# A change to a kernel

A Trainium2 kernel in raw Bass. Each change is traced through the code before it is run; then its result is given, and at the end why.

## The inputs

From the reference program:

~~~python
kernel_name = 'mk_vit_tower_cls_d1_tok_img768_r4_59e121'
~~~

The reference program's inputs, by name, type and shape:

~~~text
x: float32 [4, 3, 512, 192]
cls_tok: float32 [1, 1, 192]
L0_tok_freq_bands: float32 [6]
L0_tok_W: float32 [192, 6912]
L0_attn_norm1_w: float32 [192]
L0_attn_norm2_w: float32 [192]
L0_attn_wq: float32 [192, 512]
L0_attn_wk: float32 [192, 512]
L0_attn_wv: float32 [192, 192]
L0_attn_wo: float32 [192, 192]
L0_attn_bo: float32 [192]
L0_attn_u_param: float32 [8, 64]
L0_attn_v_param: float32 [8, 64]
L0_attn_w_pos: float32 [8, 64, 32]
L0_attn_w1: float32 [192, 384]
L0_attn_b1: float32 [384]
L0_attn_w2: float32 [384, 192]
L0_attn_b2: float32 [192]
L0_ffn_W1_w: float32 [192, 576]
L0_ffn_W1_b: float32 [576]
L0_ffn_W2_w: float32 [192, 192]
L0_ffn_W2_b: float32 [192]
L0_ffn_r_w: float32 [192, 8]
L0_ffn_r_b: float32 [8]
L0_ffn_fc_w: float32 [8, 192, 768]
L0_ffn_fc_b: float32 [8, 768]
L0_ffn_proj_w: float32 [8, 768, 192]
L0_ffn_proj_b: float32 [8, 192]
L0_ffn_ln1_w: float32 [192]
L0_ffn_ln1_b: float32 [192]
L0_ffn_ln2_w: float32 [192]
L0_ffn_ln2_b: float32 [192]
~~~

## The kernel

This version passes the check below. Parts that the changes do not touch are left out, as marked.

~~~python
from contextlib import ExitStack
import math
import numpy as np
import concourse.bass as bass
from concourse import mybir
ALU = mybir.AluOpType
ACT = mybir.ActivationFunctionType
AX = mybir.AxisListType
F32 = mybir.dt.float32
F32R = mybir.dt.float32r
BF16 = mybir.dt.bfloat16
U32 = mybir.dt.uint32
B = 4
N = 512
L = N + 1
D = 192
DC = D // 2
BANDS = 6
XK = 3 * D
PADL = L + 1
HALF = PADL // 2
WINS = 2 * B
TOK = B * PADL
TILE = 112
TILES = [(t * TILE, min(TILE, L - t * TILE)) for t in range(5)]
NT = len(TILES)
WROWS = 112
H1, DK1, DV1, NPOS = 8, 64, 24, 32
# ... lines 29 to 32 left out
VW = 32
# ... lines 34 to 36 left out
MAGIC = 12582912.0
NO_SIGN = 0x7FFFFFFF
TWO_PI = 6.283185307179586
EPS = 1e-5
BIG = 1e30
GROUPS = [(c0, 2, f) for c0 in (0, 2) for f in range(BANDS)] + [(4, 1, j) for j in range(BANDS // 2)]
UNITS = [(c0 + i, f) for c0, n, f in GROUPS for i in range(n)]
NE = len(GROUPS)
NU = len(UNITS)
class Shared:
    pass
def stand_alone(eng, passed):
    eng.sem_inc(passed, 1)
def embed_phase(nc, s):
    NF = 3
# ... lines 52 to 66 stand in the diff
    with ExitStack() as ctx:
        sb = lambda n, sh, dt=F32: ctx.enter_context(nc.sbuf_tensor(n, sh, dt))
        x = sb("x", [128, 5, N])
        w = sb("w", [128, 2 * NE, D])
        raw = s.place.rearrange("p (g j n) -> p g j n", g=NPAIR, j=2)
# ... lines 72 to 94 stand in the diff
                    if g == max(0, GROUPS.index((c - c % 2, 2 if c < 4 else 1, 0)) - 3):
                        sp.dma_start(x[:, c, :], s.d["xT"][0, c]).then_inc(x_in[c], 16)
                k0 = 2 * first_unit[g]
# ... lines 98 to 158 stand in the diff
                dve.tensor_scalar(aturn[:, r, 0:n, :].bitcast(U32), turn[:, r, 0:n, :].bitcast(U32), NO_SIGN, None,
                                  ALU.bitwise_and).then_inc(aturn_done, 1)
            def split_weights(g):
# ... lines 162 to 218 stand in the diff
                n, r = GROUPS[g][1], g % NF
# ... lines 220 to 226 stand in the diff
            def split_weights(g):
                act.wait_ge(raw_in[g], 16)
                act.copy(w_parts[:, g, :, 0, :], raw[:, g]).then_inc(w_hi, 1)
            def first_parts(b, g):
                r = g % NF
# ... lines 232 to 238 stand in the diff
                    split_weights(g)
                    first_parts(0, g)
            with act.Fori(1, B) as b:
                for g in range(NE):
# ... lines 243 to 251 stand in the diff
                    pe.wait_ge(w_in[g], 16)
                def native(j):
                    pe.wait_ge((sin_done, cos_done)[j], b * NE + g + 1)
                    k = 2 * g + j
                    for m in range(4):
                        ends = g == NE - 1 and j == 1
                        mm = pe.matmul(sums[m][:, 0:D], feat[:, r, j, 0, 128 * m:128 * m + 128], w[:, k, :],
                                       start=False, stop=ends)
                        if ends:
                            mm.then_inc(sums_done, 1)
                    return mm
                def split():
                    if first:
                        pe.wait_ge(w_lo, g + 1)
                    pe.wait_ge(hi_done, b * NPAIR + g + 1)
                    pe.wait_ge(lo_done, b * NPAIR + g + 1)
                    for j in range(2):
                        for m in range(4):
                            begins = g == j == 0
                            if begins and not first:
                                pe.wait_ge(tokens_done, b * 4 - 3 + m)
                            f = lambda part: parts[:, r, part, j, 128 * m:128 * m + 128]
                            pe.matmul(sums[m][:, 0:2 * D], f(0), w_parts[:, g, j, :, :].rearrange("p a n -> p (a n)"),
                                      start=begins, stop=False)
                            mm = pe.matmul(sums[m][:, 0:D], f(1), w_parts[:, g, j, 0, :], start=False, stop=False)
                    return mm
                if g == 0:
                    split()
                mm = native(0)
                mm = native(1)
                if n == 2 and g:
                    mm = split()
                if g < NE - 1:
                    mm.then_inc(feat_free, 1)
# ... lines 286 to 320 stand in the diff
        sem("mean_set"), sem("mean_done"), sem("centered"), sem("squared"), sem("var_done"), sem("root_done"),
        sem("inverted"), sem("set_done"), sem("spread"), sem("weighted_done"), sem("scaled_done"), sem("weight_in"), sem("spilled"))
    early_in = sem("early_in")
    kinds = (["weighted"] if weighted is not None else []) + (["scaled"] if scaled is not None else [])
    NK, NGR = len(kinds), WINS // G4
    SPREAD = 4
    with ExitStack() as ctx:
        sb = lambda n, sh, dt=F32: ctx.enter_context(nc.sbuf_tensor(f"{tag}_{n}", sh, dt))
        sq = sb("sq", [DC, 2, B, PADL])
        root = sb("root", [128, NGR, NK, HALF])
        mean_w = sb("mean_w", [DC, DC])
        one_hot = sb("one_hot", [128, G4, DC])
        bias = sb("bias", [128, NK])
        weight = sb("weight", [DC, 2])
        c_of = scaled if scaled is not None and center else src
        mean = [s.bank[i][0:DC, 0:HALF] for i in range(2)]
        var = [s.bank[2 + i][:, 0:HALF] for i in range(NGR)]
# ... lines 338 to 355 stand in the diff
            for k in range(G4):
                pool.wait_ge(set_done, k + 1)
                pool.memset(one_hot[32 * k:32 * k + 1, k, :], 1.0).then_inc(set_done, 1)
            for k, kind in enumerate(kinds):
                pool.wait_ge(set_done, G4 + k + 1)
                pool.memset(bias[:, k:k + 1], EPS * EPS if kind == "weighted" and scaled is not None else EPS).then_inc(set_done, 1)
            if weighted is not None:
                pool.wait_ge(set_done, G4 + NK + 1)
                pool.memset(weighted[DC:DC + 1, :, :, :], 1.0).then_inc(set_done, 1)
            pool.wait_ge(set_done, G4 + NK + 1 + (weighted is not None))
        @block.tensor
        def _(pe):
# ... lines 368 to 381 left out
            def hand_back(gr):
                for n in range(G4 * NK * gr, G4 * NK * gr + G4 * NK):
                    w, k = order[n]
                    pe.wait_ge(inverted, gr * NK + k + 1)
                    if n >= SPREAD:
                        done = [order[m][1] for m in range(n - SPREAD + 1)]
                        before = done[-1]
                        pe.wait_ge(weighted_done if kinds[before] == "weighted" else scaled_done, done.count(before))
# ... lines 390 to 403 left out
        def _(act):
            for gr in range(NGR):
# ... lines 406 to 411 left out
                for k, kind in enumerate(kinds):
                    act.activation(root[:, gr, k, :], var[gr], ACT.Sqrt, bias=bias[:, k:k + 1],
                                   scale=1.0 + EPS if kind == "weighted" and scaled is not None else 1.0).then_inc(root_done, 1)
        @block.vector
        def _(dve):
            def invert(gr):
                for k in range(NK):
                    dve.wait_ge(root_done, gr * NK + k + 1)
                    dve.reciprocal(root[:, gr, k, :], root[:, gr, k, :]).then_inc(inverted, 1)
            dve.memset(mean_w[:, :], 1.0 / D).then_inc(mean_set, 1)
            if center:
                for w in range(WINS):
                    dve.wait_ge(mean_done, w + 1)
                    dve.tensor_tensor(win(c_of, w), win(src, w), both(mean[w % 2]), ALU.subtract).then_inc(centered, 1)
# ... lines 426 to 428 left out
            for n, (w, k) in enumerate(order):
# ... lines 430 to 438 left out
                else:
# ... lines 440 to 443 left out
                    dve.tensor_tensor(win(scaled, w), win(c_of, w), both(rows[n % SPREAD]), ALU.mult).then_inc(scaled_done, 1)
def attention_phase(nc, s):
# ... lines 446 to 449 left out
    RT, MR, TT = 4, 5, LATE + 1
# ... lines 451 to 458 left out
    RING = s.RING
    sem = lambda n: s.sem(f"a_{n}")
    (table_set, image_in, made, hi_done, prod_free, copied_k, part1, rest1, part2, part3, stacked) = (
        sem("table_set"), sem("image_in"), sem("made"), sem("hi_done"),
        sem("prod_free"), sem("copied_k"), sem("part1"), sem("rest1"), sem("part2"), sem("part3"),
        [sem(f"stacked{i}") for i in range(2)])
    (pos_done, pos_out_a, pos_out_d, scores_done, biased, exp_done, flipped, put_a, put_d) = (
        sem("pos_done"), sem("pos_out_a"), sem("pos_out_d"), sem("scores_done"), sem("biased"), sem("exp_done"),
        sem("flipped"), sem("put_a"), sem("put_d"))
    passed = sem("passed")
    stored, bias_in = [sem(f"stored{i}") for i in range(RING)], [sem(f"bias_in{i}") for i in range(MR)]
    (total_inv, weighed, values_done, values_out, wo_done, image_done, pad_set) = (
        sem("total_inv"), sem("weighed"), sem("values_done"), sem("values_out"), sem("wo_done"), sem("image_done"),
        sem("pad_set"))
# ... lines 473 to 484 left out
    with ExitStack() as ctx:
        sb = lambda n, sh, dt=F32: ctx.enter_context(nc.sbuf_tensor(f"a_{n}", sh, dt))
        wq, wk, wv, wqpos, wo, bo = s.wq, s.wk, s.wv, s.wqpos, s.wo, s.bo
# ... lines 488 to 493 left out
        rest = sb("rest", [128, PADL])
        qpos = sb("qpos", [3 * NPOS, H1, PADL], BF16)
        pos = sb("pos", [TILE, RT, PADL])
        bias = sb("bias", [TILE, MR, PADL])
        scores = sb("scores", [TILE, TT, NT * TILE])
        least, total, inv = sb("least", [TILE, TT]), sb("total", [TILE, TT]), sb("inv", [TILE, TT])
        probsT = sb("probsT", [TILE, SLOTS, NT, PADL])
        on = sb("on", [128, 2, PADL])
# ... lines 502 to 575 left out
        def _(pe):
# ... lines 577 to 595 left out
            def image(b, more):
# ... lines 597 to 635 left out
                def flip(g):
# ... lines 637 to 721 left out
        def _(act):
            def take(i, n, pair):
                kind, p = PRODS[n]
                whole = psum2(pair)
# ... lines 726 to 735 left out
                for e in range(2):
                    dst = (q if kind == "q" else kh)[0:DK1, 2 * p + e, 0:PADL]
# ... lines 738 to 745 left out
            def image(b, more):
# ... lines 747 to 752 left out
                def put(g):
# ... lines 754 to 757 left out
                    src = s.psum[0:TILE, 6, 0:3 * TILE].rearrange("p (j n) -> p j n", j=3)[:, :, 0:r]
                    act.copy(probsT[:, slot(g // NT), 0:3, i0:i0 + r], src).then_inc(put_a, 1)
                def weigh(g):
                    i0, r = TILES[g % NT]
                    act.wait_ge(biased, b * NG + g + 1)
                    act.activation(scores[0:r, g % TT, 0:PADL], scores[0:r, g % TT, 0:PADL], ACT.Exp,
                                   bias=least[0:r, g % TT:g % TT + 1], scale=-1.0,
# ... lines 765 to 803 left out
        def _(dve):
            dve.tensor_copy(table[:, :], s.raw_table).then_inc(table_set, 1)
            dve.wait_ge(pad_set, 5)
            def load_image(i):
                dve.tensor_copy(h1[:, :, :], s.h1T[:, :, bass.ds(i, 1), :].rearrange("p c b n -> p c (b n)")).then_inc(image_in, 1)
            def take(i, n, pair):
                kind, p = PRODS[n]
                whole = psum2(pair)
# ... lines 812 to 826 left out
                else:
                    for e in range(2):
                        h = 2 * p + e
                        dve.wait_ge(hi_done, i * NHI + first_parts(n) + e + 1)
                        first = (q if kind == "q" else kh)[0:DK1, h, 0:PADL]
# ... lines 832 to 844 left out
            def image(b, more):
# ... lines 846 to 862 left out
                def put(g):
# ... lines 864 to 867 left out
                    src = s.psum[0:TILE, 7, 0:2 * TILE].rearrange("p (j n) -> p j n", j=2)[:, :, 0:r]
# ... lines 869 to 903 left out
def mlp_phase(nc, s):
    sem = lambda n: s.sem(f"m_{n}")
    w_hi, w_lo, x_hi, x_lo = (
        sem("w_hi"), sem("w_lo"), sem("x_hi"), sem("x_lo"))
    up_done, gelu_done, hidden_hi, hidden_lo, down_done, added, summed = (
        sem("up_done"), sem("gelu_done"), sem("hidden_hi"), sem("hidden_lo"), sem("down_done"), sem("added"), sem("summed"))
    MC = FF1 // 128
    EVEN = HALF - HALF % 2
# ... lines 912 to 914 left out
    with ExitStack() as ctx:
        sb = lambda n, sh, dt=F32: ctx.enter_context(nc.sbuf_tensor(f"m_{n}", sh, dt))
# ... lines 917 to 919 left out
        whole = sb("whole", [128, 2, MC, PADL - EVEN])
# ... lines 921 to 1005 left out
def channel_attention_phase(nc, s):
    sem = lambda n: s.sem(f"c_{n}")
    (set_done, image_in, qk_done, qk_out, gram_done, masked, exp_done, inverted, weighed, turned, turned_out,
     v_done, v_out, o_done, o_out, stored, flipped, flipped_out, out_done, added) = (
# ... lines 1010 to 1013 left out
    passed, loaded = sem("passed"), [sem(f"loaded{b}") for b in range(B)]
    SCALE = -1.0 / float(np.sqrt(np.float32(L)))
    with ExitStack() as ctx:
        sb = lambda n, sh, dt=F32: ctx.enter_context(nc.sbuf_tensor(f"c_{n}", sh, dt))
# ... lines 1018 to 1022 left out
        least, total, inv = sb("least", [DC, 2]), sb("total", [DC, 2]), sb("inv", [DC, 2])
# ... lines 1024 to 1043 left out
        def _(pe):
# ... lines 1045 to 1078 left out
            def turn_over(b):
                pe.wait_ge(loaded[b], 16 * NT)
                if b:
                    pe.wait_ge(flipped_out, 2 * b)
                for c in range(2):
                    for t, (i0, r) in enumerate(TILES):
                        out = s.bank[2 * c + t // 3][0:DC, TILE * (t % 3):TILE * (t % 3) + r]
                        mm = pe.transpose(out, rows[0:r, b, t, DC * c:DC * c + DC], s.ident[0:r, 0:r])
                    mm.then_inc(flipped, 1)
# ... lines 1088 to 1118 left out
        def _(dve):
# ... lines 1120 to 1140 left out
            def take_flips(b):
                if b >= 2:
                    dve.wait_ge(out_done, 2 * b - 2)
                for c in range(2):
                    dve.wait_ge(flipped, b * 2 + c + 1)
                    dve.tensor_copy(o[:, b % 2, c, 0:3 * TILE], s.bank[2 * c][0:DC, 0:3 * TILE])
                    dve.tensor_copy(o[:, b % 2, c, 3 * TILE:L], s.bank[2 * c + 1][0:DC, 0:L - 3 * TILE]).then_inc(flipped_out, 1)
# ... lines 1148 to 1158 left out
def global_norm_phase(nc, s, tag, t, weight_cols, bias_cols):
    sem = lambda n: s.sem(f"{tag}_{n}")
# ... lines 1161 to 1165 left out
    with ExitStack() as ctx:
        sb = lambda n, sh, dt=F32: ctx.enter_context(nc.sbuf_tensor(f"{tag}_{n}", sh, dt))
        weight, bias = sb("weight", [DC, 2]), sb("bias", [DC, 2])
        mean_w, var_w, eps = sb("mean_w", [DC, DC]), sb("var_w", [DC, DC]), sb("eps", [DC, 1])
        sums, squares = sb("sums", [DC, B]), sb("squares", [DC, B])
        mean, neg_mean, rstd = sb("mean", [DC, 1]), sb("neg_mean", [DC, 1]), sb("rstd", [DC, 1])
        scale, shift = sb("scale", [DC, 2]), sb("shift", [DC, 2])
# ... lines 1173 to 1211 left out
        def _(act):
# ... lines 1213 to 1221 left out
            act.activation(t[0:DC, 0, :, :], t[0:DC, 0, :, :], ACT.Identity, bias=shift[:, 0:1],
                           scale=scale[:, 0:1]).then_inc(normed, 1)
def experts_phase(nc, s):
    sem = lambda n: s.sem(f"e_{n}")
# ... lines 1226 to 1230 left out
    passed = sem("passed")
    fc_in, proj_in = [sem(f"fc_in{k}") for k in range(TOPK)], [sem(f"proj_in{k}") for k in range(TOPK)]
    bias_in, weighed, based, x_hi, x_lo, w_hi, w_lo = (
# ... lines 1234 to 1236 left out
    GB = 3
    WIDE = HALF + 1
    with ExitStack() as ctx:
        sb = lambda n, sh, dt=F32: ctx.enter_context(nc.sbuf_tensor(f"e_{n}", sh, dt))
# ... lines 1241 to 1246 left out
        neg, total, inv = sb("neg", [B, 1]), sb("total", [B, 1]), sb("inv", [B, 1])
# ... lines 1248 to 1255 left out
        whole = sb("whole", [128, GB, PADL])
# ... lines 1257 to 1369 left out
        def _(dve):
# ... lines 1371 to 1392 left out
            def split_weights(b, k):
                n = (b * TOPK + k) * 2
                dve.wait_ge(w_hi, n + 1)
                dve.tensor_tensor(fc_parts[:, k, 1], fc[0:DC + 1, k], fc_parts[:, k, 0].bitcast(F32), ALU.subtract).then_inc(w_lo, 1)
                dve.wait_ge(w_hi, n + 2)
                dve.tensor_tensor(proj_parts[:, k, 1], proj[:, k], proj_parts[:, k, 0].bitcast(F32), ALU.subtract).then_inc(w_lo, 1)
            def add_biases(b):
                dve.wait_ge(x_lo, b + 1)
                for c in range(2):
                    y = s.yT[:, c, bass.ds(b, 1), :]
                    bias = pb[:, bass.ds(b, 1), 0, c:c + 1].rearrange("p b k -> p (b k)")
                    dve.tensor_scalar(y, y, bias, None, ALU.add).then_inc(based, 1)
            def image(b, more):
                for k in range(TOPK):
                    for m in range(HC):
                        dve.wait_ge(hidden_hi, (b * TOPK + k) * HC + m + 1)
                        dve.tensor_tensor(hidden[:, 1, m, 0:PADL], whole[:, m % GB, :], hidden[:, 0, m, 0:PADL].bitcast(F32),
                                          ALU.subtract).then_inc(hidden_lo, 1)
# ... lines 1411 to 1416 left out
                    for c in range(2):
# ... lines 1418 to 1422 left out
                        dve.scalar_tensor_tensor(out=y, in0=psum2(2 + c, DC), scalar=gate_k, in1=y,
                                                 op0=ALU.mult, op1=ALU.add).then_inc(added, 1)
            split_weights(0, 0)
            dve.wait_ge(bias_in, 16 * B * TOPK)
            dve.tensor_tensor(pb[:, :, :, :], pb[:, :, :, :],
                              gates[:, :, 0:TOPK].unsqueeze(3).broadcast_to([DC, B, TOPK, 2]), ALU.mult).then_inc(weighed, 1)
            dve.wait_ge(weighed, 1)
            dve.tensor_tensor(pb[:, :, 0, :], pb[:, :, 0, :], pb[:, :, 1, :], ALU.add).then_inc(weighed, 1)
# ... lines 1431 to 1435 left out
def output_phase(nc, s):
    sem = lambda n: s.sem(f"o_{n}")
    summed, flipped, copied = sem("summed"), sem("flipped"), sem("copied")
    stored = sem("stored")
    BANKS = 6
    with ExitStack() as ctx:
# ... lines 1442 to 1445 left out
        def _(dve):
            for b in range(B):
                dve.tensor_tensor(s.yT[:, :, b, :], s.yT[:, :, b, :], s.hT[:, :, b, :], ALU.add).then_inc(summed, 1)
        @block.tensor
        def _(pe):
            for n, (b, i0, r) in enumerate(where):
# ... lines 1452 to 1456 left out
                mm.then_inc(flipped, 1)
        @block.scalar
        def _(act):
            for n, (b, i0, r) in enumerate(where):
                act.wait_ge(flipped, n + 1)
                act.copy(rows[0:r, b, i0 // TILE, :], s.bank[n % BANKS][0:r, 0:D]).then_inc(copied, 1)
        @block.sync
        def _(sp):
            whole = (NT - 1) * TILE
            for b in range(B):
                sp.wait_ge(copied, NT * b + NT - 1)
                sp.dma_start(s.out[b, 0:whole, :].rearrange("(t r) d -> r t d", r=TILE), rows[:, b, 0:NT - 1, :]).then_inc(stored, 16)
                sp.wait_ge(copied, NT * b + NT)
                sp.dma_start(s.out[b, whole:L, :], rows[0:L - whole, b, NT - 1, :]).then_inc(stored, 16)
# ... lines 1471 to 1479 left out
def program(nc, d):
    with ExitStack() as ctx:
        s = Shared()
        s.d, s.out = d, d["out"]
        sb = lambda n, sh, dt=F32: ctx.enter_context(nc.sbuf_tensor(n, sh, dt))
# ... lines 1485 to 1492 left out
        s.sem = semaphore
        s.psum = ctx.enter_context(nc.psum_tensor("psum", [128, 8, 512], F32))
        s.bank = [s.psum[:, i, :] for i in range(8)]
        s.ident = sb("ident", [128, 128])
        s.RING, s.PITCH = 20, 2 * L
        s.shear = nc.dram_tensor("shear", [s.RING, TILE + 1, s.PITCH], F32).ap()
        s.h_kept = nc.dram_tensor("h_kept", [DC, 2, B, PADL], F32).ap()
        s.lo_done = s.sem("lo_done")
        s.yT_place, s.h1T_place = sb("yT", [128, 2, B, PADL]), sb("h1T", [128, 2, B, PADL])
        s.yT, s.h1T = s.yT_place[0:DC], s.h1T_place[0:DC + 1]
        s.place = sb("place", [128, 12 * 2 * D])
        room = carve(s.place)
# ... lines 1505 to 1514 stand in the diff
        s.m_w1, s.m_w2, s.m_b2 = sb("m_w1", [WROWS, 2, FF1]), sb("m_w2", [128, FF1 // 128, D]), sb("m_b2", [DC, 2])
        s.c_w1, s.c_w2, s.c_b2 = sb("c_w1", [WROWS, 2, 3 * D]), sb("c_w2", [DC, 2, D]), sb("c_b2", [DC, 2])
        s.c_mask = sb("c_mask", [DC, DC])
        norm_phase(nc, s, "n3", s.yT, center=False, weighted=s.h1T, weight_cols=s.d["norm2_cols"],
                   early=[(s.m_w1, s.d["m_w1"]), (s.m_w2, s.d["m_w2"]), (s.m_b2, s.d["m_b2"]), (s.hT, s.h_kept),
                          (s.c_w1, s.d["c_w1"]), (s.c_w2, s.d["c_w2"]), (s.c_b2, s.d["c_b2"]), (s.c_mask, s.d["c_mask"])])
        mlp_phase(nc, s)
        norm_phase(nc, s, "n4", s.hT, scaled=s.yT)
        channel_attention_phase(nc, s)
        free_semaphores()
        global_norm_phase(nc, s, "g1", s.yT, s.d["ln1_w_cols"], s.d["ln1_b_cols"])
        experts_phase(nc, s)
        global_norm_phase(nc, s, "g2", s.yT, s.d["ln2_w_cols"], s.d["ln2_b_cols"])
        output_phase(nc, s)
def position_table():
# ... lines 1530 to 1534 left out
    near = (np.abs(d)[None] <= width[:, None]).astype(np.float32)
# ... lines 1536 to 1539 left out
def layouts(i):
# ... lines 1541 to 1543 left out
    xT = np.empty((B, 5, 128, N), f32)
    xT[:, :4] = x[:, :512].reshape(B, 4, 128, N)
    xT[:, 4, :64] = x[:, 512:]
    xT[:, 4, 64:] = x[:, 512:]
    a["xT"] = xT
    w = np.asarray(i["L0_tok_W"]).reshape(D, XK, 2, BANDS).transpose(1, 3, 2, 0)
    wT = np.empty((NU, 2, 128, D), f32)
    fr = np.asarray(i["L0_tok_freq_bands"])
    freq = np.empty((128, NU), f32)
    for u, (c, f) in enumerate(UNITS):
        if c < 4:
            wT[u] = w[128 * c:128 * c + 128, f].transpose(1, 0, 2)
            freq[:, u] = fr[f]
        else:
            for half, g in ((0, f), (1, f + BANDS // 2)):
                wT[u, :, 64 * half:64 * half + 64] = w[512:, g].transpose(1, 0, 2)
# ... lines 1560 to 1566 stand in the diff
        t = np.zeros((WROWS, 2, m), f32)
        t[:DC] = np.asarray(k).reshape(2, DC, m).transpose(1, 0, 2)
        t[DC, 1] = row
        return t
    a["a_wq"] = with_row(i["L0_attn_wq"], np.asarray(i["L0_attn_u_param"]).ravel(), H1 * DK1)
    a["a_wk"] = with_row(i["L0_attn_wk"], 0, H1 * DK1)
    wv = np.zeros((D, H1, VW), f32)
    wv[:, :, :DV1] = np.asarray(i["L0_attn_wv"]).reshape(D, H1, DV1)
    a["a_wv"] = with_row(wv.reshape(D, H1 * VW), 0, H1 * VW)
    wqT = np.zeros((DK1, H1, 2, DC + 1), f32)
    wqT[:, :, :, :DC] = np.asarray(i["L0_attn_wq"]).reshape(2, DC, H1, DK1).transpose(3, 2, 0, 1)
    wqT[:, :, 1, DC] = np.asarray(i["L0_attn_v_param"]).T
    a["a_wqT"] = wqT
    a["a_wpos"] = np.asarray(i["L0_attn_w_pos"]).transpose(1, 0, 2)
    wo = np.zeros((2, G4, VW, D), f32)
# ... lines 1582 to 1616 left out
~~~

## The check

Each version is built for the chip and then run in the instruction-level simulator with its race detector on. The run must end, and the outputs must be finite and agree with the reference within bounds. A version can fail by a data race, a semaphore race, a deadlock, NaN or inf, wrong values, a read of memory that it has not written, or a refusal by the build. The simulator fills memory that was never written with NaN and refuses most reads of bytes that still belong to an earlier tile.

## Change 1, to the kernel above

~~~diff
--- before.py
+++ after.py
@@ -52,15 +52,19 @@
     sem = s.sem
     x_in, w_in = [sem(f"x_in{c}") for c in range(5)], [sem(f"w_in{g}") for g in range(NE)]
     raw_in = [sem(f"raw_in{g}") for g in range(NE)]
-    freq_in, ident_in, cls_in = sem("freq_in"), sem("ident_in"), sem("cls_in")
-    half_pi_set, pad_set, cls_set, zero_set, zeroed = (
-        sem("half_pi_set"), sem("pad_set"), sem("cls_set"), sem("zero_set"), sem("zeroed"))
-    cycled, shifted, turn_done, aturn_done = sem("cycled"), sem("shifted"), sem("turn_done"), sem("aturn_done")
+    freq_in, ident_in, cls_in, zeroed = sem("freq_in"), sem("ident_in"), sem("cls_in"), sem("zeroed")
+    consts_set, edges_set = sem("consts_set"), sem("edges_set")
+    shifted, rounded, turn_done, aturn_done = sem("shifted"), sem("rounded"), sem("turn_done"), sem("aturn_done")
     sin_done, cos_done, feat_free, passed = sem("sin_done"), sem("cos_done"), sem("feat_free"), sem("turns_passed")
-    w_hi, w_lo, hi_done, lo_done, halved = sem("w_hi"), sem("w_lo"), sem("hi_done"), sem("feat_lo"), sem("halved")
+    w_hi, w_lo, hi_done, lo_done = sem("w_hi"), sem("w_lo"), sem("hi_done"), sem("feat_lo")
     pairs = [g for g in range(NE) if GROUPS[g][1] == 2]
     NPAIR = len(pairs)
-    sums_done, tokens_done, flipped, embedded = sem("sums_done"), sem("tokens_done"), sem("flipped"), sem("embedded")
+    sums_done, tokens_done, stated, aggregated = sem("sums_done"), sem("tokens_done"), sem("stated"), sem("aggregated")
+    rooted, inverted, y_ready, h1_ready = sem("rooted"), sem("inverted"), sem("y_ready"), sem("h1_ready")
+    h_flipped, y_flipped, h1_flipped = sem("h_flipped"), sem("y_flipped"), sem("h1_flipped")
+    h_out, y_out, h1_out, kept = sem("h_out"), sem("y_out"), sem("h1_out"), sem("kept")
+    cls_stated, cls_rooted, cls_rows, cls_flipped, cls_cols_set, cls_set = (
+        sem("cls_stated"), sem("cls_rooted"), sem("cls_rows"), sem("cls_flipped"), sem("cls_cols_set"), sem("cls_set"))
     attn_in, merge_in, merged, merged_out = sem("attn_in"), sem("merge_in"), sem("merged"), sem("merged_out")
     last_group = [max(g for g, (c0, n, _) in enumerate(GROUPS) if c0 <= c < c0 + n) for c in range(5)]
     first_unit = [sum(n for _, n, _ in GROUPS[:g]) for g in range(NE)]
@@ -72,23 +76,32 @@
         feat = sb("feat", [128, NF, 2, 2, N])
         w_parts = sb("w_parts", [128, NPAIR, 2, 2, D], F32R)
         parts = sb("parts", [128, NF, 2, 2, N], F32R)
-        cycles = sb("cycles", [128, NF, 2, N])
-        near, turn = [t.rearrange("p c b n -> p (c b n)")[:, 0:NF * 2 * N].rearrange("p (r i n) -> p r i n", r=NF, i=2)
-                      for t in (s.yT_place, s.h1T_place)]
+        near = sb("near", [128, NF, 2, N])
+        turn = sb("turn", [128, NF, 2, N])
         aturn = near
-        tokens = sb("tokens", [128, 4, D])
-        half_pi = sb("half_pi", [128, 1])
+        tokens, y_tok, h1_tok = sb("tokens", [128, 4, D]), sb("y_tok", [128, 4, D]), sb("h1_tok", [128, 4, D])
+        stats, mean_var = sb("stats", [128, 4, 6]), sb("mean_var", [128, 4, 2])
+        roots, inv = sb("roots", [128, 2, 4]), sb("inv", [128, 2, 4])
+        h_stage = sb("h_stage", [DC, 2, PADL])
+        half_pi, eps = sb("half_pi", [128, 1]), sb("eps", [128, 2])
         freq = sb("freq", [128, NU])
-        cls_col = sb("cls_col", [DC, 2])
-        zero = sb("zero", [TILE, s.PITCH])
+        norm1 = sb("norm1", [DC, 2])
+        cls_row = sb("cls_row", [1, 3, D])
+        cls_stats, cls_mean_var = sb("cls_stats", [1, 6]), sb("cls_mean_var", [1, 2])
+        cls_roots, cls_inv = sb("cls_roots", [1, 2]), sb("cls_inv", [1, 2])
+        cls_col = sb("cls_col", [DC, 3, 2])
+        zero = sb("zero", [TILE, s.PITCH // 6])
         merge_flat = x.rearrange("p c n -> p (c n)")[0:DK1]
         wqT = merge_flat[:, 0:H1 * 2 * (DC + 1)].rearrange("p (h c m) -> p h c m", h=H1, c=2)
         wpos = merge_flat[:, H1 * 2 * (DC + 1):H1 * (2 * (DC + 1) + NPOS)].rearrange("p (h n) -> p h n", h=H1)
         sums = [s.bank[i] for i in range(4)]
         flip = [s.bank[4 + i] for i in range(2)]
+        flip_y = [s.bank[6 + i] for i in range(2)]
         block = ctx.enter_context(nc.Block(no_gpsimd_drain=True))
         @block.sync
         def _(sp):
+            sp.sem_inc(kept, 16)
+            sp.dma_start(cls_row[:, 0, :], s.d["cls_row"]).then_inc(cls_in, 16)
             sp.dma_start(freq[:, :], s.d["freq_cols"]).then_inc(freq_in, 16)
             for g in range(NE):
                 for c in range(5):
@@ -98,61 +111,75 @@
                 sp.dma_start(w[:, 2 * g:2 * g + 2, :], s.d["tok_wT"][k0:k0 + 2].rearrange("k p n -> p k n")).then_inc(w_in[g], 16)
                 if g in pairs:
                     sp.dma_start(raw[:, g], s.d["tok_wT"][k0 + 2:k0 + 4].rearrange("k p n -> p k n")).then_inc(raw_in[g], 16)
-            sp.dma_start(s.ident[:, :], s.d["ident"]).then_inc(ident_in, 16)
-            sp.dma_start(cls_col[:, :], s.d["cls_cols"]).then_inc(cls_in, 16)
-            def load_image(b):
+                if g == 1:
+                    sp.dma_start(s.ident[:, :], s.d["ident"]).then_inc(ident_in, 16)
+                    sp.dma_start(norm1[:, :], s.d["norm1_cols"]).then_inc(cls_in, 16)
+            def keep(b):
+                sp.wait_ge(h_out, b * 2 + 4)
+                sp.dma_start(s.h_kept[:, :, b, :], h_stage[:, :, :]).then_inc(kept, 16)
+            for b in range(1, B):
                 for c in range(5):
-                    sp.wait_ge(cycled, b * NE - NE + last_group[c] + 1)
-                    stand_alone(sp, passed)
-                    sp.dma_start(x[:, c, :], s.d["xT"][bass.ds(b, 1), c].rearrange("b p n -> p (b n)")).then_inc(x_in[c], 16)
-            load_image(1)
-            sp.wait_ge(w_lo, NPAIR)
-            for dst, src in ((s.wq, "a_wq"), (s.wk, "a_wk"), (s.wv, "a_wv"), (s.wo, "a_wo"), (s.bo, "a_bo"),
-                             (s.raw_table, "a_table")):
-                sp.dma_start(dst, s.d[src]).then_inc(attn_in, 16)
-            with sp.Fori(2, B) as b:
-                load_image(b)
-            sp.wait_ge(zero_set, 1)
+                    sp.wait_ge(turn_done, b * NE - NE + last_group[c] + 1)
+                    sp.dma_start(x[:, c, :], s.d["xT"][b, c]).then_inc(x_in[c], 16)
+                    if b >= 2 and c == 1:
+                        keep(b - 2)
+                if b == 1:
+                    sp.wait_ge(w_lo, NPAIR)
+                    for dst, src in ((s.wq, "a_wq"), (s.wk, "a_wk"), (s.wv, "a_wv"), (s.wo, "a_wo"), (s.bo, "a_bo"),
+                                     (s.raw_table, "a_table")):
+                        sp.dma_start(dst, s.d[src]).then_inc(attn_in, 16)
+            sp.wait_ge(edges_set, 4)
             for r in range(s.RING):
-                sp.dma_start(s.shear[r, 0:TILE], zero[:, :]).then_inc(zeroed, 16)
-            sp.wait_ge(cycled, B * NE)
+                sp.dma_start(s.shear[r, 0:TILE].rearrange("r (a c) -> r a c", a=6),
+                             zero[:, :].unsqueeze(1).broadcast_to([TILE, 6, s.PITCH // 6])).then_inc(zeroed, 16)
+            keep(B - 2)
+            sp.wait_ge(turn_done, B * NE)
             sp.dma_start(wqT, s.d["a_wqT"]).then_inc(merge_in, 16)
             sp.dma_start(wpos, s.d["a_wpos"]).then_inc(merge_in, 16)
+            keep(B - 1)
             sp.wait_ge(attn_in, 16 * 6)
             sp.wait_ge(zeroed, 16 * s.RING)
+            sp.wait_ge(kept, 16 * B + 16)
         @block.gpsimd
         def _(pool):
-            pool.memset(zero[:, :], 0.0).then_inc(zero_set, 1)
-            pool.wait_ge(zero_set, 1)
+            pool.memset(zero[:, :], 0.0).then_inc(edges_set, 1)
+            pool.wait_ge(edges_set, 1)
+            pool.memset(s.h1T[DC:DC + 1, :, :, :], 1.0).then_inc(edges_set, 1)
+            pool.wait_ge(edges_set, 2)
+            pool.memset(s.h1T[0:DC, :, :, L:PADL], 0.0).then_inc(edges_set, 1)
+            pool.wait_ge(edges_set, 3)
+            pool.memset(s.yT[:, :, :, L:PADL], 0.0).then_inc(edges_set, 1)
+            pool.wait_ge(edges_set, 4)
         @block.vector
         def _(dve):
-            dve.memset(half_pi[:, :], TWO_PI / 4).then_inc(half_pi_set, 1)
-            dve.memset(s.hT[:, :, :, L:PADL], 0.0).then_inc(pad_set, 1)
-            dve.wait_ge(freq_in, 16)
-            def cycle(b, g, first):
+            dve.sem_inc(h_out, 2)
+            dve.memset(half_pi[:, :], TWO_PI / 4).then_inc(consts_set, 1)
+            dve.memset(eps[:, 0:1], EPS).then_inc(consts_set, 1)
+            dve.memset(eps[:, 1:2], EPS * EPS).then_inc(consts_set, 1)
+            dve.memset(h_stage[:, :, L:PADL], 0.0).then_inc(consts_set, 1)
+            def shift(b, g, first):
                 c0, n, f = GROUPS[g]
                 u, r = first_unit[g], g % NF
                 if f == 0:
                     for c in range(c0, c0 + n):
                         dve.wait_ge(x_in[c], b * 16 + 16)
                 if g >= NF or not first:
-                    dve.wait_ge(turn_done, b * NE + g - NF + 1)
+                    dve.wait_ge(cos_done, b * NE + g - NF + 1)
                 if not first:
                     stand_alone(dve, passed)
-                dve.tensor_scalar(cycles[:, r, 0:n, :], x[:, c0:c0 + n, :], freq[:, u:u + 1], None, ALU.mult).then_inc(cycled, 1)
-            def shift(b, g, first):
-                n, r = GROUPS[g][1], g % NF
-                dve.wait_ge(cycled, b * NE + g + 1)
-                if g >= NF or not first:
-                    dve.wait_ge(cos_done, b * NE + g - NF + 1)
-                dve.tensor_scalar(near[:, r, 0:n, :], cycles[:, r, 0:n, :], MAGIC, None, ALU.add).then_inc(shifted, 1)
-            def reduce(b, g, first):
+                dve.tensor_scalar(near[:, r, 0:n, :], x[:, c0:c0 + n, :], freq[:, u:u + 1], MAGIC, ALU.mult, ALU.add).then_inc(shifted, 1)
+            def whole(b, g):
                 n, r = GROUPS[g][1], g % NF
                 dve.wait_ge(shifted, b * NE + g + 1)
+                dve.tensor_scalar(near[:, r, 0:n, :], near[:, r, 0:n, :], MAGIC, None, ALU.subtract).then_inc(rounded, 1)
+            def reduce(b, g, first):
+                c0, n, f = GROUPS[g]
+                u, r = first_unit[g], g % NF
+                dve.wait_ge(rounded, b * NE + g + 1)
                 if g >= NF or not first:
                     dve.wait_ge(sin_done, b * NE + g - NF + 1)
-                dve.scalar_tensor_tensor(out=turn[:, r, 0:n, :], in0=near[:, r, 0:n, :], scalar=MAGIC, in1=cycles[:, r, 0:n, :],
-                                         op0=ALU.subtract, op1=ALU.subtract).then_inc(turn_done, 1)
+                dve.scalar_tensor_tensor(out=turn[:, r, 0:n, :], in0=x[:, c0:c0 + n, :], scalar=freq[:, u:u + 1], in1=near[:, r, 0:n, :],
+                                         op0=ALU.mult, op1=ALU.subtract).then_inc(turn_done, 1)
             def absolute(b, g):
                 n, r = GROUPS[g][1], g % NF
                 dve.wait_ge(turn_done, b * NE + g + 1)
@@ -162,57 +189,96 @@
                 dve.wait_ge(w_hi, g + 1)
                 dve.tensor_tensor(w_parts[:, g, :, 1, :], raw[:, g], w_parts[:, g, :, 0, :].bitcast(F32),
                                   ALU.subtract).then_inc(w_lo, 1)
-            def rest(b, g, first):
+            def rest(b, g):
                 r = g % NF
                 dve.wait_ge(hi_done, b * NPAIR + g + 1)
                 dve.tensor_tensor(parts[:, r, 1], feat[:, r, :, 1, :], parts[:, r, 0].bitcast(F32), ALU.subtract).then_inc(lo_done, 1)
-            def take_sums(b):
-                for m in range(5):
-                    if m < 4:
-                        dve.wait_ge(sums_done, b * 4 + m + 1)
-                        dve.tensor_copy(tokens[:, m, :], sums[m][:, 0:D]).then_inc(halved, 1)
-                    if m >= 1:
-                        dve.wait_ge(halved, b * 4 + m)
-                        dve.tensor_tensor(tokens[:, m - 1, :], tokens[:, m - 1, :], sums[m - 1][:, D:2 * D],
-                                          ALU.add).then_inc(tokens_done, 1)
-            def take_flips(b):
-                for c in range(2):
-                    dve.wait_ge(flipped, b * 2 + c + 1)
-                    dve.tensor_copy(s.hT[:, c, bass.ds(b, 1), 1:L], flip[c][0:DC, :].unsqueeze(1)).then_inc(embedded, 1)
+            def take_sums(i):
+                dve.wait_ge(h_flipped, i * 2 + 2)
+                for m in range(4):
+                    dve.wait_ge(sums_done, i * 4 + m + 1)
+                    dve.tensor_copy(tokens[:, m, :], sums[m][:, 0:D]).then_inc(stated, 1)
+                for m in range(4):
+                    dve.wait_ge(stated, i * 8 + m + 1)
+                    dve.tensor_tensor(tokens[:, m, :], tokens[:, m, :], sums[m][:, D:2 * D], ALU.add).then_inc(tokens_done, 1)
+                for m in range(4):
+                    dve.wait_ge(tokens_done, i * 4 + m + 1)
+                    dve.bn_stats(stats[:, m, :], tokens[:, m, :]).then_inc(stated, 1)
+                dve.wait_ge(rooted, i + 1)
+                dve.wait_ge(stated, i * 8 + 8)
+                stand_alone(dve, passed)
+                for m in range(4):
+                    dve.bn_aggr(mean_var[:, m, :], stats[:, m, :]).then_inc(aggregated, 1)
+            def normalize(i):
+                dve.wait_ge(rooted, i + 2)
+                dve.reciprocal(inv[:, :, :], roots[:, :, :]).then_inc(inverted, 1)
+                dve.wait_ge(inverted, i + 1)
+                dve.wait_ge(y_flipped, i * 2 + 2)
+                for m in range(4):
+                    dve.tensor_scalar(y_tok[:, m, :], tokens[:, m, :], mean_var[:, m, 0:1], inv[:, 0, m:m + 1],
+                                      ALU.subtract, ALU.mult).then_inc(y_ready, 1)
+                dve.wait_ge(h1_flipped, i * 2 + 2)
+                for m in range(4):
+                    dve.tensor_scalar(h1_tok[:, m, :], tokens[:, m, :], mean_var[:, m, 0:1], inv[:, 1, m:m + 1],
+                                      ALU.subtract, ALU.mult).then_inc(h1_ready, 1)
+            def take_flips(i):
+                dve.wait_ge(kept, i * 16 + 16)
+                for c in range(2):
+                    dve.wait_ge(h_flipped, i * 2 + 2 + c + 1)
+                    dve.tensor_copy(h_stage[:, c, 1:L], flip[c][0:DC, :]).then_inc(h_out, 1)
             def image(b, first=False, more=True):
                 for g in range(NE):
+                    if g + 1 < NE:
+                        whole(b, g + 1)
+                    elif more:
+                        whole(b + 1, 0)
+                    reduce(b, g, first)
                     if g + 2 < NE:
-                        cycle(b, g + 2, first)
+                        shift(b, g + 2, first)
                     elif more:
-                        cycle(b + 1, g + 2 - NE, False)
-                    reduce(b, g, first)
-                    if g + 1 < NE:
-                        shift(b, g + 1, first)
-                    elif more:
-                        shift(b + 1, 0, False)
+                        shift(b + 1, g + 2 - NE, False)
                     absolute(b, g)
                     if g - 1 in pairs:
-                        rest(b, g - 1, first)
+                        rest(b, g - 1)
                     if first and g in pairs:
                         split_weights(g)
                     if not first and g == 1:
                         take_sums(b - 1)
-                    if not first and g == 2:
+                    if not first and g == 4:
                         take_flips(b - 1)
-            cycle(0, 0, True)
-            cycle(0, 1, True)
+                        normalize(b - 1)
+            dve.wait_ge(cls_in, 32)
+            dve.bn_stats(cls_stats[:, :], cls_row[:, 0, :]).then_inc(cls_stated, 1)
+            dve.wait_ge(cls_stated, 1)
+            dve.bn_aggr(cls_mean_var[:, :], cls_stats[:, :]).then_inc(cls_stated, 1)
+            dve.wait_ge(freq_in, 16)
             shift(0, 0, True)
+            shift(0, 1, True)
+            whole(0, 0)
+            dve.wait_ge(cls_rooted, 1)
+            dve.reciprocal(cls_inv[:, :], cls_roots[:, :]).then_inc(cls_rooted, 1)
+            dve.wait_ge(cls_rooted, 2)
+            for k in range(2):
+                dve.tensor_scalar(cls_row[:, 1 + k, :], cls_row[:, 0, :], cls_mean_var[:, 0:1], cls_inv[:, k:k + 1],
+                                  ALU.subtract, ALU.mult).then_inc(cls_rows, 1)
             image(0, first=True)
+            dve.wait_ge(cls_flipped, 1)
+            dve.tensor_copy(cls_col[:, :, :], flip_y[0][0:DC, 0:6].rearrange("p (k c) -> p k c", k=3)).then_inc(cls_cols_set, 1)
+            dve.wait_ge(cls_cols_set, 1)
+            dve.tensor_copy(h_stage[:, :, 0:1], cls_col[:, 0, :].unsqueeze(2)).then_inc(cls_set, 1)
+            for c in range(2):
+                dve.tensor_copy(s.yT[:, c, :, 0:1], cls_col[:, 1, c:c + 1].unsqueeze(2).broadcast_to([DC, B, 1])).then_inc(cls_set, 1)
+                dve.tensor_scalar(s.h1T[0:DC, c, :, 0:1], cls_col[:, 2, c:c + 1].unsqueeze(2).broadcast_to([DC, B, 1]), norm1[:, c:c + 1],
+                                  None, ALU.mult).then_inc(cls_set, 1)
+            dve.wait_ge(cls_set, 5)
             with dve.Fori(1, B - 1) as b:
                 image(b)
             image(B - 1, more=False)
             take_sums(B - 1)
             take_flips(B - 1)
+            normalize(B - 1)
             dve.wait_ge(merged, 1)
-            dve.tensor_copy(s.wqpos[:, :, :], s.psum[0:DC + 1, 6:8, 0:H1 * NPOS]).then_inc(merged_out, 1)
-            dve.wait_ge(cls_in, 16)
-            for b in range(B):
-                dve.tensor_copy(s.hT[:, :, b, 0:1], cls_col[:, :].unsqueeze(2)).then_inc(cls_set, 1)
+            dve.tensor_copy(s.wqpos[:, :, :], s.psum[0:DC + 1, 0:2, 0:H1 * NPOS]).then_inc(merged_out, 1)
         @block.scalar
         def _(act):
             def group(b, g, first):
@@ -220,7 +286,7 @@
                 act.wait_ge(turn_done, b * NE + g + 1)
                 if g >= NF or not first:
                     act.wait_ge(feat_free, b * NE + g - NF + 1)
-                act.activation(feat[:, r, 0, 0:n, :], turn[:, r, 0:n, :], ACT.Sin, scale=-TWO_PI).then_inc(sin_done, 1)
+                act.activation(feat[:, r, 0, 0:n, :], turn[:, r, 0:n, :], ACT.Sin, scale=TWO_PI).then_inc(sin_done, 1)
                 act.wait_ge(aturn_done, b * NE + g + 1)
                 act.activation(feat[:, r, 1, 0:n, :], aturn[:, r, 0:n, :], ACT.Sin,
                                bias=half_pi[:, :], scale=-TWO_PI).then_inc(cos_done, 1)
@@ -232,7 +298,29 @@
                 act.wait_ge(sin_done, b * NE + g + 1)
                 act.wait_ge(cos_done, b * NE + g + 1)
                 act.copy(parts[:, r, 0], feat[:, r, :, 1, :]).then_inc(hi_done, 1)
-            act.wait_ge(half_pi_set, 1)
+            def take_roots(i):
+                act.wait_ge(aggregated, i * 4 + 4)
+                for k in range(2):
+                    root = act.activation(roots[:, k, :], mean_var[:, :, 1], ACT.Sqrt, bias=eps[:, k:k + 1],
+                                          scale=1.0 + EPS * k)
+                root.then_inc(rooted, 1)
+            def take_y(i):
+                for c in range(2):
+                    act.wait_ge(y_flipped, i * 2 + 2 + c + 1)
+                    act.copy(s.yT[:, c, bass.ds(i, 1), 1:L].rearrange("p b n -> p (b n)"), flip_y[c][0:DC, :]).then_inc(y_out, 1)
+            def take_h1(i):
+                for c in range(2):
+                    act.wait_ge(h1_flipped, i * 2 + 2 + c + 1)
+                    act.activation(s.h1T[0:DC, c, bass.ds(i, 1), 1:L].rearrange("p b n -> p (b n)"), flip[c][0:DC, :], ACT.Copy,
+                                   scale=norm1[:, c:c + 1]).then_inc(h1_out, 1)
+            act.wait_ge(consts_set, 4)
+            act.sem_inc(rooted, 1)
+            act.sem_inc(y_out, 2)
+            act.sem_inc(h1_out, 2)
+            act.wait_ge(cls_stated, 2)
+            for k in range(2):
+                root = act.activation(cls_roots[:, k:k + 1], cls_mean_var[:, 1:2], ACT.Sqrt, bias=eps[0:1, k:k + 1], scale=1.0 + EPS * k)
+            root.then_inc(cls_rooted, 1)
             for g in range(NE):
                 group(0, g, True)
                 if g in pairs:
@@ -243,9 +331,20 @@
                     group(b, g, False)
                     if g in pairs:
                         first_parts(b, g)
+                    if g == 3:
+                        take_roots(b - 1)
+                    if g == 9:
+                        take_y(b - 1)
+                    if g == 10:
+                        take_h1(b - 1)
+            take_roots(B - 1)
+            take_y(B - 1)
+            take_h1(B - 1)
         @block.tensor
         def _(pe):
-            pe.sem_inc(embedded, 2)
+            pe.sem_inc(h_flipped, 2)
+            pe.sem_inc(y_flipped, 2)
+            pe.sem_inc(h1_flipped, 2)
             def group(b, g, first):
                 n, r = GROUPS[g][1], g % NF
                 if first:
@@ -286,35 +385,55 @@
                 else:
                     pe.wait_ge(sums_done, b * 4 + 4)
                     pe.sem_inc(feat_free, 1)
-            def turn_over(b):
-                pe.wait_ge(embedded, b * 2 + 2)
+            def turn_over(i, src, out, ready, flipped, free, freed):
+                pe.wait_ge(free, freed)
                 for c in range(2):
                     for m in range(4):
-                        pe.wait_ge(tokens_done, b * 4 + m + 1)
-                        mm = pe.transpose(flip[c][0:DC, 128 * m:128 * m + 128],
-                                          tokens[:, m, DC * c:DC * c + DC], s.ident[:, :])
+                        pe.wait_ge(ready, i * 4 + m + 1)
+                        mm = pe.transpose(out[c][0:DC, 128 * m:128 * m + 128], src[:, m, DC * c:DC * c + DC], s.ident[:, :])
                     mm.then_inc(flipped, 1)
+            def turn_h(i):
+                turn_over(i, tokens, flip, tokens_done, h_flipped, h1_out, i * 2 + 2)
+            def turn_y(i):
+                turn_over(i, y_tok, flip_y, y_ready, y_flipped, y_out, i * 2 + 2)
+            def turn_h1(i):
+                turn_over(i, h1_tok, flip, h1_ready, h1_flipped, h_out, i * 2 + 4)
             def image(b, first):
                 for g in range(NE):
                     group(b, g, first)
                     if not first and g == 0:
-                        turn_over(b - 1)
+                        turn_h(b - 1)
+                    if not first and g == 5:
+                        turn_y(b - 1)
+                    if not first and g == 6:
+                        turn_h1(b - 1)
+                    if first and g == 3:
+                        pe.wait_ge(ident_in, 16)
+                        pe.wait_ge(cls_rows, 2)
+                        for k in range(3):
+                            for c in range(2):
+                                mm = pe.transpose(flip_y[0][0:DC, 2 * k + c:2 * k + c + 1], cls_row[:, k, DC * c:DC * c + DC],
+                                                  s.ident[0:1, 0:1])
+                        mm.then_inc(cls_flipped, 1)
             image(0, True)
-            pe.wait_ge(ident_in, 16)
+            pe.wait_ge(cls_cols_set, 1)
             with pe.Fori(1, B) as b:
                 image(b, False)
+            turn_h(B - 1)
             pe.wait_ge(merge_in, 32)
+            pe.wait_ge(tokens_done, 4 * B)
             for c in range(2):
                 for h in range(H1):
-                    mm = pe.matmul(s.bank[6 + c][0:DC + 1, NPOS * h:NPOS * h + NPOS], wqT[:, h, c, :], wpos[:, h, :],
+                    mm = pe.matmul(s.bank[c][0:DC + 1, NPOS * h:NPOS * h + NPOS], wqT[:, h, c, :], wpos[:, h, :],
                                    start=True, stop=True)
             mm.then_inc(merged, 1)
-            turn_over(B - 1)
+            turn_y(B - 1)
+            turn_h1(B - 1)
 def win(t, w):
     return t[0:DC, :, w // 2, (w % 2) * HALF:(w % 2) * HALF + HALF]
 def both(ap):
     return ap.unsqueeze(1).broadcast_to([DC, 2, HALF])
-def norm_phase(nc, s, tag, src, center=True, scaled=None, weighted=None, weight_cols=None, spill=None, early=()):
+def norm_phase(nc, s, tag, src, center=True, scaled=None, weighted=None, weight_cols=None, early=()):
     sem = lambda n: s.sem(f"{tag}_{n}")
     (mean_set, mean_done, centered, squared, var_done, root_done, inverted, set_done, spread, weighted_done, scaled_done, weight_in,
      spilled) = (
@@ -338,18 +457,15 @@
         rows = [s.bank[4 + i][0:DC, 0:HALF] for i in range(SPREAD)]
         order = [(G4 * gr + w, k) for gr in range(NGR) for w in range(G4) for k in range(NK)]
         block = ctx.enter_context(nc.Block(no_gpsimd_drain=True))
-        if weighted is not None or spill:
+        if weighted is not None:
             @block.sync
             def _(sp):
-                if weighted is not None:
+                if True:
                     sp.dma_start(weight[:, :], weight_cols).then_inc(weight_in, 16)
                 for dst, src in early:
                     sp.dma_start(dst[:], src).then_inc(early_in, 16)
                 if early:
                     sp.wait_ge(early_in, 16 * len(early))
-                if spill:
-                    sp.dma_start(spill[0], spill[1]).then_inc(spilled, 16)
-                    sp.wait_ge(spilled, 16)
         @block.gpsimd
         def _(pool):
             pool.memset(one_hot[:, :, :], 0.0).then_inc(set_done, 1)
@@ -1505,10 +1621,7 @@
         s.wq, s.wk, s.wv = room(WROWS, 2, H1 * DK1), room(WROWS, 2, H1 * DK1), room(WROWS, 2, H1 * VW)
         s.wqpos, s.wo, s.bo = room(DC + 1, 2, H1 * NPOS), room(128, 2, D), room(DC, 2)
         s.raw_table = room(3 * NPOS, PADL)
-        with nc.sbuf_tensor("hT", [DC, 2, B, PADL], F32) as s.hT:
-            embed_phase(nc, s)
-            norm_phase(nc, s, "n1", s.hT, scaled=s.yT, weighted=s.h1T, weight_cols=s.d["norm1_cols"],
-                       spill=(s.h_kept, s.hT[:, :, :, :]))
+        embed_phase(nc, s)
         attention_phase(nc, s)
         free_semaphores()
         s.hT = ctx.enter_context(nc.sbuf_tensor("h_again", [DC, 2, B, PADL], F32))
@@ -1560,7 +1673,7 @@
                 freq[64 * half:64 * half + 64, u] = fr[g]
     a["tok_wT"] = wT.reshape(2 * NU, 128, D)
     a["freq_cols"] = freq
-    a["cls_cols"] = np.asarray(i["cls_tok"]).reshape(2, DC).T
+    a["cls_row"] = np.asarray(i["cls_tok"]).reshape(1, D)
     cols = lambda k: np.asarray(i[k]).reshape(2, DC).T
     a["norm1_cols"] = cols("L0_attn_norm1_w")
     def with_row(k, row, m):
~~~

### Trace

1. Hunks in order.
- Semaphores: `cycled`, `halved`, `embedded` and others go. `rounded`, `stated`, `rooted`, `kept`, the flip/out sets and the `cls_*` set arrive.
- Buffers: `near` and `turn` get their own SBUF. `y_tok`, `h1_tok`, statistics, `h_stage` and cls rows are new. `zero` shrinks to 171 columns. `flip_y` takes banks 6 and 7.
- SP: unrolled image loads, `keep(b)` stores, broadcast zeroing of `shear`.
- Pool: `edges_set` memsets. DVE: new phase arithmetic, token-layout norm, cls path. ACT: roots, `take_y`, `take_h1`. PE: three turn-overs per image, cls transposes, merge into banks 0 and 1.
- `norm_phase` loses spill. `hT` and n1 go. `cls_cols` becomes `cls_row`.

2. Space, in bytes per partition.
- Persistent: `ident` 512, `yT` 16448, `h1T` 16448, `place` 18432; sum 51840.
- Embed, large: x 10240, w 23040, feat 24576, w_parts 36864, parts 24576, near and turn 24576, three token tiles 9216; sum 153088.
- Embed, rest: statistics and roots 192, h_stage 4112, cls_row 2304, zero 684, remaining small tiles 200; sum 7492.
- Total 212420. The Trainium skill's SBUF page gives 224 − 16, or about 208 KiB (about 212,800). Slack is about 400; rounding each small tile to 32 bytes costs about 220 more. It fits on the printed allocations. Lines 1485 to 1492 are left out.

3. Semaphores. The changed embed declarations go from 21 names to 35, which is +14. The removed n1 held 13 plus `early_in`, also 14. There is no net growth before `free_semaphores()`.

4. Phase arithmetic. `near` = x·freq + MAGIC, then `whole` subtracts MAGIC, then turn = x·freq − near. The old turn was near − cycles, so the sign flips, and Sin's scale changes from −TWO_PI to TWO_PI. The cosine uses |turn|, which is unchanged. Same-engine reads wait on `shifted`, `rounded` and `turn_done`. Reuse of `near[r]` waits on `cos_done` of g−3, whose ACT reader is the last user. Closed.

5. Is x overwritten while `reduce` reads it? SP now waits `turn_done`, incremented by `reduce`, for `last_group` (5, 5, 11, 11, 14). Image 1, c=0 waits 6. The merge weights wait 60 = B·NE. Closed.

6. SP order with `keep`. At b=2, after c=1 (turn_done ≥ 21, image 1 group 5), `keep(0)` waits h_out ≥ 4. `dve.sem_inc(h_out, 2)` plus `take_flips(0)` at image 1, g=4 gives 4. `take_flips(1)` waits kept ≥ 32 = 16 + keep(0). `take_flips(3)` waits 64 = 16 + 3·16, and `keep(2)` is issued before SP's final waits. The last wait, 80, covers all four stores. No cycle.

7. `sp.sem_inc(kept, 16)` precedes DMA use of `kept`. The Trainium skill's DMA page says a DMA semaphore must be 0 at first DMA use and waited in multiples of 16. Can the offset make an early pass? `keep(0)` needs h_out 4, reached only after DVE has passed kept ≥ 16. At most one store is in flight per threshold, since keep(i+1) needs `take_flips(i+1)`, which needs kept for i. Counts are unambiguous, so no semaphore race is visible. The stated zero rule leaves a residual risk.

8. Image 1 on DVE, ACT and PE.
- DVE g=1: `take_sums(0)` waits h_flipped ≥ 2 (PE's initial 2), then sums_done 1..4. Stated reaches 4 after the copies and 8 after `bn_stats`. rooted ≥ 1 is met by ACT's initial increment. `bn_aggr` brings aggregated to 4.
- PE group 0 begins bank m only after tokens_done 1+m, then `turn_h(0)` with h1_out ≥ 2.
- ACT g=3 needs feat_free from PE group 0, available, then `take_roots(0)` gives rooted 2.
- DVE g=4 first finishes `shift(1,6)` on cos_done of group 3, then takes flips (h_flipped 3, 4) and normalizes (rooted ≥ 2, y_flipped ≥ 2, h1_flipped ≥ 2).
- PE g=5 turns y, g=6 turns h1 with h_out ≥ 4. ACT g=9 and g=10 drain them; reaching g=10 needs feat_free of group 7, which follows the turn-overs. No wait closes back.

9. Middle and last trips. For i=1: `take_sums(1)` waits h_flipped 4 and rooted 2; `turn_h(1)` waits h1_out 4 from `take_h1(0)`. For i=3: `turn_h(3)` waits h1_out 8 = 2+6. The merge waits tokens_done 16, so banks 0 and 1 are already read. `turn_y(3)` waits y_out 8, `turn_h1(3)` waits h_out 10. DVE copies wqpos from banks 0 and 1 while PE writes 6/7 then 4/5, so no bank is shared.

10. Do tokens and flip banks survive? `normalize(i)` reads tokens on DVE before its `h1_ready` increments, which PE waits for in `turn_h1(i)` ahead of the `sums_done` that DVE's next `take_sums` waits for. PE's read is fenced by h_flipped. Bank 4/5 alternates h, h1: `h_out` fences the DVE read and `h1_out` the ACT read. y_tok and h1_tok are fenced by their flipped counts. `mean_var` is rewritten only after `rooted` i+1, and `inv` is read after `inverted`.

11. Cls path. DVE waits cls_in 32, the sum of both DMAs. ACT waits cls_stated 2, which also orders its `norm1` reads after that DMA. PE waits ident_in and cls_rows 2, writing six one-column transposes to bank 6 from in [1,96] and identity [1,1]. PE waits `cls_cols_set` before the loop can reuse bank 6. Column 0 of h_stage, yT and h1T is written before cls_set 5. Shapes [96,2,1] and [96,4,1] agree.

12. Norm values. The first norm is c/√(v+e). The second norm of it is c/√(v(1+e)+e²), matching bias EPS² and scale 1+EPS for k=1, multiplied by norm1 as h1T. Column L of yT, h1T and h_stage is zero, and partition 96 of h1T is 1.0, all in disjoint bytes. Pool's writes end at edges_set 4.

13. Is ACT.Copy with a pointer scale legal? The Trainium skill's ScalarE pages allow pointer scale for every table but give Copy its own operand handling, so a small doubt stays. The zeroing DMA has a step-0 source dim, and the DMA page says a source may repeat. 6·171 = 1026 matches PITCH.

14. Weighing. No race, cycle or value fault follows from the printed lines. The riskiest new access is the DVE rewrite of `h_stage` against the store in flight, closed by `dve.wait_ge(kept, i * 16 + 16)`. Remaining risks are the pre-incremented DMA semaphore, the slack of about 400 bytes and the Copy form. The forecast is a pass.

Verdict before the run: it passes the check (chance of passing: 77 in 100).

### Result

The version passed the check. It also gave the right result on a Trainium2 chip.

## Why change 1 passed

A near version failed with a data race:

~~~text
RaceCondition: Serialization hazard (Pool instruction with Q7 core 6 writing SBUF partitions 96-111 then Pool instruction with Q7 core 0 writing SBUF partitions 96-111): the earlier instruction is Pool instruction #5 and engine Pool is only synchronized with Pool instructions through #4 when the current instruction issues; two Q7 cores both reading, or both writing, the same 16 SBUF partitions at the same time can corrupt data and hang the Pool engine (seen on trn2 hardware). Make the Pool engine wait for the earlier instruction's completion before it issues the current one.
Earlier instruction:
[cut]
~~~

From that version to this one:

~~~diff
--- before.py
+++ after.py
@@ -129,5 +129,5 @@
                                      (s.raw_table, "a_table")):
                         sp.dma_start(dst, s.d[src]).then_inc(attn_in, 16)
-            sp.wait_ge(consts_set, 1)
+            sp.wait_ge(edges_set, 4)
             for r in range(s.RING):
                 sp.dma_start(s.shear[r, 0:TILE].rearrange("r (a c) -> r a c", a=6),
@@ -143,10 +143,12 @@
         @block.gpsimd
         def _(pool):
-            pool.memset(zero[:, :], 0.0).then_inc(consts_set, 1)
+            pool.memset(zero[:, :], 0.0).then_inc(edges_set, 1)
+            pool.wait_ge(edges_set, 1)
             pool.memset(s.h1T[DC:DC + 1, :, :, :], 1.0).then_inc(edges_set, 1)
+            pool.wait_ge(edges_set, 2)
             pool.memset(s.h1T[0:DC, :, :, L:PADL], 0.0).then_inc(edges_set, 1)
+            pool.wait_ge(edges_set, 3)
             pool.memset(s.yT[:, :, :, L:PADL], 0.0).then_inc(edges_set, 1)
-            pool.wait_ge(edges_set, 3)
-            pool.wait_ge(consts_set, 1)
+            pool.wait_ge(edges_set, 4)
         @block.vector
         def _(dve):
@@ -155,5 +157,5 @@
             dve.memset(eps[:, 0:1], EPS).then_inc(consts_set, 1)
             dve.memset(eps[:, 1:2], EPS * EPS).then_inc(consts_set, 1)
-            dve.memset(h_stage[:, :, L:PADL], 0.0).then_inc(edges_set, 1)
+            dve.memset(h_stage[:, :, L:PADL], 0.0).then_inc(consts_set, 1)
             def shift(b, g, first):
                 c0, n, f = GROUPS[g]
~~~

The place that could most easily break is Pool's run of memsets. `zero` has 112 partitions from start 0, so Q7 core 6 writes 96-111. `s.h1T[DC:DC + 1, ...]` starts at partition 96, so core 0, counted from the operand's start, serves 96-111. The bytes differ, but the deciding rule, stated by the message, forbids two Q7 cores writing the same 16 partitions at once. The Trainium skill's GPSIMD page adds that consecutive Pool instructions are no barrier between cores.

`pool.wait_ge(edges_set, 1)` between the two memsets keeps this right. The near version lacked it. Its message names core 6, then core 0, on 96-111, which fits only this pair among the printed Pool memsets of `embed_phase`, though it names no buffer. The later memsets start at 0 and cover 96 partitions (cores 0-5), so the waits for 2 and 3 are not what this message demands.

The near version also let Pool and DVE both increment `consts_set`, while SP waited for 1 before reading `zero`. Now only Pool increments `edges_set`, SP waits for 4, and the four DVE memsets alone feed `consts_set`.

The trace in hindsight. The forecast was right. The waits, image-loop counts, 14-for-14 semaphore balance and 212420-byte total all recount. Steps 6, 8 and 9 carried the pass by tracing the cross-engine loop.

Step 12 checked Pool only by "disjoint bytes" and the end value 4. It never compared the cores of `zero` and the row at 96, which is where the near version failed. Step 14 named `h_stage` as riskiest instead.

The result settles, for this kernel, the space doubt of step 2, which rested on left-out lines 1485 to 1492, and the Copy with pointer scale of step 13. The pre-incremented `kept` of step 7 did no harm in the simulator or the chip run.

To carry over. When a change adds back-to-back Pool memsets with different start partitions, number the Q7 cores from each operand's start and require a completion wait wherever two different cores reach the same 16 partitions, even if the bytes are disjoint.
